# A change to a kernel

A Trainium2 kernel in raw Bass. Each change is traced through the code before it is run; then its result is given, and at the end why.

## The inputs

From the reference program:

~~~python
kernel_name = 'mk_xattn_ffn_d2_seqx_r4_5df01b'
~~~

The reference program's inputs, by name, type and shape:

~~~text
x: float32 [2, 1024, 256]
ctx_1024: float32 [2, 154, 256]
mask_SxS2_fk1: float32 [1024, 154]
L0_xattn_Wq: float32 [256, 256]
L0_xattn_bq: float32 [256]
L0_xattn_Wk: float32 [256, 256]
L0_xattn_bk: float32 [256]
L0_xattn_Wv: float32 [256, 256]
L0_xattn_bv: float32 [256]
L0_ffn_w_router: float32 [16, 256]
L0_ffn_gate_up_proj: float32 [16, 256, 1024]
L0_ffn_down_proj: float32 [16, 512, 256]
L0_ffn_w_gate: float32 [512, 256]
L0_ffn_w_up: float32 [512, 256]
L0_ffn_w_down: float32 [256, 512]
L1_xattn_fm_w: float32 [16, 16]
L1_xattn_fm_b: float32 [16]
L1_xattn_fc_w: float32 [256, 512]
L1_xattn_fc_b: float32 [256]
L1_ffn_centroids: float32 [64, 256]
L1_ffn_expert_biases: float32 [64]
L1_ffn_Ws_up: float32 [256, 128]
L1_ffn_Ws_down: float32 [128, 256]
L1_ffn_W_up: float32 [64, 256, 128]
L1_ffn_W_down: float32 [64, 128, 256]
~~~

## The kernel

This version passes the check below. Parts that the changes do not touch are left out, as marked.

~~~python
import math
from contextlib import ExitStack
import concourse.bass as bass
from concourse import mybir
F32 = mybir.dt.float32
F16 = mybir.dt.float16
I32 = mybir.dt.int32
U32 = mybir.dt.uint32
ALU = mybir.AluOpType
ACT = mybir.ActivationFunctionType
X_AXIS = mybir.AxisListType.X
P = 128
BANK = 512
LN_EPS = 1e-5
MASKED = -1000000000.0
def build(nc, x, ctxT, mask, WqT, bq, Wk, bk, Wv, bv, w_routerT, gate_up, down, w_gateT, w_upT, w_downT,
          fm_wT, fm_b, fc_wT, fc_b, centroidsT, expert_biases, Ws_up, Ws_down, W_up, W_down, out):
    TOK, D = x.shape
    NB, _, S2 = ctxT.shape
    NT = TOK // P
    TPB = NT // NB
    KC = D // P
    SL = S2 - P
# ... lines 24 to 28 left out
    TOP1 = 8
    HD = fm_b.shape[0]
    NH = D // HD
    FD = 2 * HD
    HG = P // FD
    NG = NH // HG
# ... lines 35 to 52 left out
    with ctx:
        def sb(name, shape, dt=F32):
            return ctx.enter_context(nc.sbuf_tensor(name, shape, dt))
# ... lines 56 to 92 left out
        for name, before in (("x1T_ps", "x0T_ps"), ("x1T", "x0T"), ("up1_ps", "eg0_ps"), ("h1", "sg0x"), ("h1T_ps", "eu0_ps"), ("h1T", "e0T"),
                             ("dn1_ps", "dn0"), ("y1_1", "y0")):
            LATER[name] = (before, NX0)
        def S(name):
            name = STEPS[name][0] if name in STEPS else name
            name = LATER[name][0] if name in LATER else name
            if name not in sems:
                sems[name] = ctx.enter_context(nc.semaphore(name))
            return sems[name]
        def nth(name, n):
            if name in LATER:
                return n + LATER[name][1]
            if name not in STEPS:
                return n
            _, step, steps = STEPS[name]
            return n * steps + (step - steps)
        def some(n):
            return not (isinstance(n, int) and n <= 0)
        X = sb("X", [P, NT, D])
        ident = sb("ident", [P, P])
# ... lines 113 to 119 left out
        neg_half = sb("neg_half", [P, NT])
        stats = sb("stats", [P, 6])
        mv_all = sb("mv_all", [P, NT, 2])
        rstd_all = sb("rstd_all", [P, NT])
        mv = sb("mv", [P, 2])
        var_eps = sb("var_eps", [P, 1])
        rstd = sb("rstd", [P, 1])
        small = sb("small", [P, 64])
        rank = sb("rank", [P, NT, E0])
        sel = sb("sel", [P, NT, E1], F16)
        weight = sb("weight", [P, NT, E1])
        sel_sum = sb("sel_sum", [P, E1], F16)
        tiles_of = sb("tiles_of", [P, 6])
        tiles16 = sb("tiles16", [P, 1 + P], F16)
# ... lines 134 to 145 left out
        slots8 = sb("slots8", [P, TOP1])
        slot1 = sb("slot1", [P, NT * TOP1], I32)
# ... lines 148 to 157 left out
        head_of = sb("head_of", [P, HG])
        log_scale = sb("log_scale", [P, 1])
        one_col = sb("one_col", [P, 1])
        den = sb("den", [P, 2 * HG])
# ... lines 162 to 171 left out
        nmax2 = sb("nmax2", [P, 2, HG])
# ... lines 173 to 197 left out
        cT = r(NB, KC, S2)
        cL = r(NB, KC, SL * HG)
        wk, wq, wv = r(KC, D), r(KC, D), r(KC, D)
        bkc, bqc, bvb = r(KC), r(KC), r(D)
        kT = r(NB, KC, S2)
        qk = r(NB, KC, S2)
        bqk = r(NB, S2)
        v0 = r(NB, 2, D)
        msk = r(TPB, S2)
        xn1, xn1T, s0, p0, p0T = r(D), r(KC, P), r(S2), r(2, P), r(2, P)
# ... lines 208 to 212 left out
        head_at = r(HG, SL)
# ... lines 214 to 218 left out
        LATE = 24
        r = carver(R, NUP + (E1 - LATE) * D)
        prob = r(2, S2 * HG)
# ... lines 222 to 228 stand in the diff
        fcb, ebb = q(D), q(E1)
        fm2, fmr, fmc, fmk = q(2, P), q(P), q(1), q(1)
        xn4T = q(KC, P)
# ... lines 232 to 236 left out
        sums1 = R[:, 0:SUMS * TOP1 * D].rearrange("p (n k d) -> p n k d", n=SUMS, k=TOP1)
        PS = ctx.enter_context(nc.psum_tensor("PS", [P, 8, BANK], F32))
        def bank(b):
            return PS[:, b, :]
# ... lines 241 to 255 left out
        def xn4(t):
            return pay[:, t % PAY, 0:D]
        def row(ap, t):
            return ap[:, bass.ts(t, 1), :].rearrange("p a d -> p (a d)")
        @block.sync
        def _(sp):
# ... lines 262 to 322 left out
            for i in range(PAY):
                sp.wait_ge(S(f"queued{i}"), 16 * TOP1 * (NT // PAY))
# ... lines 325 to 337 left out
            for t in range(NT):
                if t >= SUMS:
                    sp.wait_ge(S("final"), t - SUMS + 1)
                sp.dma_start(sums1[:, t % SUMS], routed1[DUMPS + t * P * TOP1:DUMPS + (t + 1) * P * TOP1, :].rearrange("(p k) d -> p k d", k=TOP1)).then_inc(S(f"sums_in{t % SUMS}"), 16)
# ... lines 342 to 365 left out
        def route_vector(dve, key, one_lo, one_hi, E, NX, per, L):
# ... lines 367 to 374 left out
            dve.tensor_scalar(tiles16[0:E, 1:1 + P], ones16[0:E, :], tiles_of[0:E, 1:2], None, ALU.mult).then_inc(S("tiles"), 1)
# ... lines 376 to 428 left out
        def _(pe):
# ... lines 430 to 557 left out
            pe.wait_ge(S("fmc"), 1)
            def context_features(b):
                if some(b):
                    pe.wait_ge(S("kbd"), NG * HG * b)
# ... lines 562 to 580 left out
            def x0_T(n, k):
# ... lines 582 to 586 left out
                for c in range(KC):
                    i = pe.transpose(bank(4 + p)[:, c * P:(c + 1) * P], g0[:, k, c * P:(c + 1) * P], ident[:, :])
# ... lines 589 to 611 left out
            def experts0(n):
                for k in range(RING):
# ... lines 614 to 616 left out
                    elif not (isinstance(n, int) and n == GROUPS0 - 1):
# ... lines 618 to 620 left out
                    elif not (isinstance(n, int) and n == 0):
# ... lines 622 to 624 left out
            pe.wait_ge(S("kbd"), NB * NG * HG)
            pe.wait_ge(S("vb"), NB)
            pe.wait_ge(S("vl"), NB)
            x0_T(0, 0)
            group_loop(pe, GROUPS0, experts0)
            expert_down0(GROUPS0 - 1, RING - 1)
            pe.wait_ge(S("y0"), NX0)
# ... lines 632 to 666 stand in the diff
                    if some((NG // 2) * t + g // 2):
                        pe.wait_ge(S("of"), (NG // 2) * t + g // 2)
                o = bank(6)[:, p * HG * VW:(p + 1) * HG * VW]
                pe.matmul(o, leftT[0:SL * HG, p, :], vl[0:SL * HG, b, HG * g:HG * (g + 1), :].rearrange("p h v -> p (h v)"), start=True, stop=True)
                for h in range(HG):
                    i = pe.matmul(o[:, h * VW:(h + 1) * VW], probT[:, p, h, :], vb[:, b, HG * g + h, :], start=False, stop=True, skip_group_check=True)
# ... lines 673 to 678 stand in the diff
            def project(t):
                pe.wait_ge(S("ofT"), t + 1)
                for g in range(NG):
                    i = pe.matmul(bank(7)[:, 0:D], ofT[:, g, :], fcw[:, g, :], start=(g == 0), stop=(g == NG - 1))
                i.then_inc(S("fc_ps"), 1)
            def xn4_T(t):
                pe.wait_ge(S("xn4"), nth("xn4", t + 1))
                for c in range(KC):
                    i = pe.transpose(bank(7)[:, c * P:(c + 1) * P], xn4(t)[:, c * P:(c + 1) * P], ident[:, :])
                i.then_inc(S("xn4T_ps"), 1)
            def logits1(t):
                pe.wait_ge(S("xn4T"), t + 1)
                for c in range(KC):
                    pe.matmul(bank(7)[:, 0:E1], xn4T[:, c, :], cen[:, c, :], start=(c == 0), stop=(c == KC - 1))
                for c in range(KC):
                    i = pe.matmul(bank(7)[:, E1:E1 + P], wsu[:, c, :], xn4T[:, c, :], start=(c == 0), stop=(c == KC - 1))
                i.then_inc(S("lg1_ps"), 1)
            def shared1(t):
                pe.wait_ge(S("sel1"), nth("sel1", t + 1))
                pe.wait_ge(S("aff"), t + 1)
                pe.matmul(bank(7)[:, 0:D], hs1T, wsd, start=True, stop=True).then_inc(S("ffn1_ps"), 1)
            def ranks1(t):
                if some(t):
                    pe.wait_ge(S("sel_sum1"), nth("sel_sum1", t))
# ... lines 703 to 763 stand in the diff
            pe.matmul(bank(1)[0:E1, 0:1], triinc[0:E1, 0:E1], tiles16[0:E1, 0:1], start=True, stop=True).then_inc(S("end1_ps"), 1)
            pe.wait_ge(S("active1"), nth("active1", 1))
            pe.matmul(bank(2)[:, 0:NX1], expert_rep[:, :], active1[0:E1, :], start=True, stop=True).then_inc(S("expert1_ps"), 1)
            pe.wait_ge(S("shift1"), nth("shift1", 1))
            pe.matmul(bank(0)[0:1, 0:NX1], tiles_of[0:E1, 3:4], active1[0:E1, :], start=True, stop=True).then_inc(S("row1_ps"), 1)
            def x1_T(j):
                k = j % RING
                pe.wait_ge(S(f"x1_in{k}"), nth(f"x1_in{k}", 16 * (j // RING + 1)))
                for c in range(KC):
                    i = pe.transpose(bank(j % 2)[:, c * P:(c + 1) * P], g1[:, k, c * P:(c + 1) * P], ident[:, :])
                i.then_inc(S("x1T_ps"), 1)
            def experts(at):
                _, e = nc.values_load_multi_w_load_instructions(expert_of[0:1, at:at + 4], engines=(pe.engine,), min_val=0, max_val=E1 - 1,
                                                                skip_runtime_bounds_check_because="the row names experts alone")
# ... lines 778 to 786 left out
            def h1_T(j):
# ... lines 788 to 790 left out
                pe.transpose(bank(4 + j % 2)[:, 0:P], h1[:, j % 4, :], ident[:, :]).then_inc(S("h1T_ps"), 1)
# ... lines 792 to 813 left out
        def _(act):
            for i in range(4):
                n = NT // 4
                act.dma_start(X[:, n * i:n * i + n, :], x_t[:, n * i:n * i + n, :]).then_inc(S("x_in"), 16)
            for b in range(NB):
                for m in range(KC):
                    act.wait_ge(S("qk_ps"), KC * b + m + 1)
                    act.activation(qk[:, b, m, :], bank(4 + 2 * b + m)[:, 0:S2], ACT.Copy, scale=QS).then_inc(S("qk"), 1)
            for b in range(NB):
                act.wait_ge(S("bqk_ps"), b + 1)
                act.activation(bqk[0:1, b, :], bank(b)[0:1, 0:S2], ACT.Copy, scale=QS).then_inc(S("bqk"), 1)
            def xn1_T(u):
# ... lines 826 to 828 left out
                act.activation(xn1T.rearrange("p c n -> p (c n)"), bank(0)[:, 0:D], ACT.Copy).then_inc(S("xn1T"), 1)
            def probs0(u):
# ... lines 831 to 835 left out
                act.activation(p0.rearrange("p c n -> p (c n)")[:, 0:S2], s0, ACT.Exp, bias=nm0[:, :], accum_out=rsum[:, :]).then_inc(S("p0"), 1)
            def probs0_T(u):
# ... lines 838 to 840 left out
                act.activation(p0T.rearrange("p c n -> p (c n)"), bank(2)[:, 0:2 * P], ACT.Copy).then_inc(S("p0T"), 1)
            def xn2_T(u):
# ... lines 843 to 845 left out
                act.activation(xn2T.rearrange("p c n -> p (c n)"), bank(4)[:, 0:D], ACT.Copy).then_inc(S("xn2T"), 1)
            def score0(t):
# ... lines 848 to 850 left out
                act.activation(sg_e[:, 0:1], best[:, 0:1], ACT.Exp, scale=-1.0).then_inc(S("sg0"), 1)
# ... lines 852 to 862 left out
            def ffn_and_next(t, coming=2):
# ... lines 864 to 867 left out
                if coming >= 2:
                    xn1_T(t + 2)
                    probs0(t + 2)
                if coming >= 1:
# ... lines 872 to 878 left out
            act.activation(fmc, bank(5)[:, 0:1], ACT.Copy).then_inc(S("fmc"), 1)
            act.wait_ge(S("fmc"), 1)
            act.wait_ge(S("log_scale"), 2)
            act.activation(fmk, fmc, ACT.Identity, bias=log_scale[:, :]).then_inc(S("fmk"), 1)
            act.wait_ge(S("fmk"), 1)
            act.wait_ge(S("setup1_zeroed"), 3)
            for b in range(NB):
                act.wait_ge(S("kf_ps"), b + 1)
                for g in range(NG):
                    for h in range(HG):
                        rows = slice(FD * h, FD * h + FD)
                        act.activation(kbd[rows, b, HG * g + h, :], bank(5 + g // 2)[rows, (g % 2) * S2:(g % 2 + 1) * S2], ACT.Exp,
                                       bias=fmk[rows, :]).then_inc(S("kbd"), 1)
                act.wait_ge(S("vf_ps"), b + 1)
                act.activation(vb[:, b, :, 0:FD], bank(7).rearrange("p (h f) -> p h f", h=NH), ACT.Exp).then_inc(S("vb"), 1)
                act.wait_ge(S("vl_ps"), b + 1)
                act.activation(vl[0:SL * HG, b, :, 0:FD], bank(1)[0:SL * HG, :].rearrange("p (h f) -> p h f", h=NH), ACT.Exp).then_inc(S("vl"), 1)
            def x0_T(n, k):
# ... lines 897 to 900 left out
                act.activation(x0T[:, k % 2].rearrange("p c n -> p (c n)"), bank(4 + k % 2)[:, 0:D], ACT.Copy).then_inc(S("x0T"), 1)
# ... lines 902 to 907 left out
            def experts0(n):
                for k in range(RING):
# ... lines 910 to 912 left out
                    elif not (isinstance(n, int) and n == GROUPS0 - 1):
                        x0_T(n + 1, 0)
            x0_T(0, 0)
# ... lines 916 to 927 stand in the diff
                    act.wait_ge(S("leftT_ps"), NG * t + g - 1)
                for h in range(HG):
                    src = bank(2 * (g % 2) + h // 2)[:, (h % 2) * S2:(h % 2 + 1) * S2]
                    i = act.activation(prob[:, g % 2].rearrange("p (k h) -> p h k", h=HG)[:, h, :], src, ACT.Exp, bias=nmax2[:, g % 2, h:h + 1])
                i.then_inc(S("prob"), 1)
            def probs1_T(t, g):
                act.wait_ge(S("leftT_ps"), NG * t + g + 1)
                if some(NG * t + g - 1):
                    act.wait_ge(S("o_ps"), NG * t + g - 1)
                act.activation(leftT[0:SL * HG, g % 2], bank(5)[0:SL * HG, 0:P], ACT.Copy).then_inc(S("leftT"), 1)
            def xn4_T(t):
                act.wait_ge(S("xn4T_ps"), nth("xn4T_ps", t + 1))
                act.activation(xn4T.rearrange("p c n -> p (c n)"), bank(7)[:, 0:D], ACT.Copy).then_inc(S("xn4T"), 1)
            def of_T(t):
                act.wait_ge(S("ofT_ps"), nth("ofT_ps", t + 1))
                if some(t):
                    act.wait_ge(S("fc_ps"), nth("fc_ps", t))
                act.activation(ofT.rearrange("p g n -> p (g n)"), bank(7), ACT.Copy).then_inc(S("ofT"), 1)
            def logits1(t):
                act.wait_ge(S("lg1_ps"), nth("lg1_ps", t + 1))
                if some(t):
# ... lines 949 to 983 stand in the diff
            def x1_T(j):
                act.wait_ge(S("x1T_ps"), nth("x1T_ps", j + 1))
                act.activation(x1T[:, j % 2].rearrange("p c n -> p (c n)"), bank(j % 2)[:, 0:D], ACT.Copy).then_inc(S("x1T"), 1)
# ... lines 987 to 991 left out
            def out_x1(j):
# ... lines 993 to 997 left out
                act.activation(y1[:, k], bank(6 + j % 2)[:, 0:D], ACT.Copy, scale=w_col[:, j % AHEAD:j % AHEAD + 1]).then_inc(S("y1_0"), 1)
# ... lines 999 to 1007 left out
            for t in range(NT):
                act.wait_ge(S("final"), t + 1)
                act.dma_start(out_t[t], X[:, t, :]).then_inc(S("out_stored"), 16)
        @block.vector
        def _(dve):
            dve.memset(ones16[:, :], 1.0).then_inc(S("dve_const"), 1)
            dve.memset(ones_row[:, :], 1.0).then_inc(S("dve_const"), 1)
            dve.memset(neg_half[:, :], -0.5).then_inc(S("neg_half"), 1)
            dve.memset(fm2, 0.0).then_inc(S("zeroed"), 1)
# ... lines 1017 to 1021 left out
            for t in range(NT):
                dve.bn_stats(weight[:, t, 0:6], X[:, t, :]).then_inc(S("stats1"), 1)
            for t in range(NT):
                dve.wait_ge(S("stats1"), t + 1)
                dve.bn_aggr(mv_all[:, t, :], weight[:, t, 0:6]).then_inc(S("mv1"), 1)
            dve.wait_ge(S("mv1"), NT)
            dve.tensor_scalar(rstd_all[:, :], mv_all[:, :, 1], LN_EPS, None, ALU.add).then_inc(S("var1"), 1)
            dve.wait_ge(S("dve_const"), 5)
            dve.wait_ge(S("ctx_in"), 16 * (NB + 6))
            for b in range(NB):
                for m in range(KC):
                    dve.wait_ge(S("kT_ps"), KC * b + m + 1)
                    dve.tensor_scalar(kT[:, b, m, :], bank(2 * b + m)[:, 0:S2], bkc[:, m:m + 1], None, ALU.add).then_inc(S("kT"), 1)
            for b in range(NB):
                dve.wait_ge(S("v_ps"), b + 1)
                dve.tensor_tensor(v0[:, b, 0, :], bank(2 + b)[:, 0:D], bvb, ALU.add).then_inc(S("v0"), 1)
            for b in range(NB):
                dve.wait_ge(S("v_ps"), NB + b + 1)
                dve.tensor_tensor(v0[0:SL, b, 1, :], bank(4 + b)[0:SL, 0:D], bvb[0:SL, :], ALU.add).then_inc(S("v0"), 1)
            dve.wait_ge(S("rstd1"), 1)
            dve.wait_ge(S("mask_in"), 16)
            def norm1(u):
                if some(u):
                    dve.wait_ge(S("xn1T_ps"), nth("xn1T_ps", u))
                dve.tensor_scalar(xn1, row(X, u), row(mv_all, u)[:, 0:1], rstd_all[:, bass.ts(u, 1)], ALU.subtract, ALU.mult).then_inc(S("xn1"), 1)
            def softmax0(u, m):
# ... lines 1048 to 1050 left out
                dve.scalar_tensor_tensor(s0, row(msk, m), MASKED, bank(1)[:, 0:S2], ALU.mult, ALU.add).then_inc(S("s0"), 1)
                dve.wait_ge(S("s0"), nth("s0", u + 1))
                dve.tensor_reduce(nm0[:, :], s0, X_AXIS, ALU.max, negate=True).then_inc(S("nm0"), 1)
            def residual1(u):
# ... lines 1055 to 1058 left out
                dve.scalar_tensor_tensor(row(X, u), bank(3)[:, 0:D], rinv[:, :], row(X, u), ALU.mult, ALU.add).then_inc(S("x1"), 1)
                dve.wait_ge(S("x1"), nth("x1", u + 1))
                dve.sem_inc(S("waited_dve"), 1)
                norm_stats(u, "2")
            def norm_stats(t, name):
                dve.bn_stats(stats[:, :], row(X, t)).then_inc(S("stats" + name), 1)
                dve.wait_ge(S("stats" + name), nth("stats" + name, t + 1))
                dve.sem_inc(S("waited_dve"), 1)
                dve.bn_aggr(mv[:, :], stats[:, :]).then_inc(S("mv" + name), 1)
                dve.wait_ge(S("mv" + name), nth("mv" + name, t + 1))
                dve.tensor_scalar(var_eps[:, :], mv[:, 1:2], LN_EPS, None, ALU.add).then_inc(S("var" + name), 1)
            def norm_apply(t, name, dst):
                dve.wait_ge(S("rstd" + name), t + 1)
                dve.tensor_scalar(dst, row(X, t), mv[:, 0:1], rstd[:, :], ALU.subtract, ALU.mult).then_inc(S("xn" + name), 1)
# ... lines 1073 to 1076 left out
            def router0(t):
# ... lines 1078 to 1084 left out
                dve.sem_inc(S("waited_dve"), 1)
                dve.max(best[:, :], lg[:, 0:E0]).then_inc(S("best0"), 1)
                dve.wait_ge(S("best0"), nth("best0", t + 1))
                dve.sem_inc(S("waited_dve"), 1)
# ... lines 1089 to 1092 left out
                dve.tensor_scalar(row(sel, t)[:, 0:E0], iota16[:, 0:E0], small[:, 0:1], None, ALU.is_equal).then_inc(S("sel0"), 1)
                dve.wait_ge(S("sg0"), nth("sg0", t + 1))
                dve.tensor_scalar(sg_d[:, 0:1], sg_e[:, 0:1], 1.0, None, ALU.add).then_inc(S("sgd0"), 1)
# ... lines 1096 to 1100 left out
                dve.tensor_scalar(xs0, xn2, sg_d[:, 1:2], None, ALU.mult).then_inc(S("xs0"), 1)
            def ranks0(t):
                dve.wait_ge(S("rank0_ps"), nth("rank0_ps", t + 1))
                dve.tensor_copy(row(rank, t)[:, 0:E0], bank(7)[:, 0:E0]).then_inc(S("rank0"), 1)
                dve.tensor_tensor(sel_sum[:, 0:E0], sel_sum[:, 0:E0], row(sel, t)[:, 0:E0], ALU.add).then_inc(S("sel_sum0"), 1)
            def gated0(t):
                dve.wait_ge(S("th0"), nth("th0", t + 1))
                dve.scalar_tensor_tensor(a0, th0, 1.0, bank(5), ALU.add, ALU.mult).then_inc(S("ha0"), 1)
            def hidden0(t):
# ... lines 1110 to 1113 left out
                dve.scalar_tensor_tensor(h0.rearrange("p c n -> p (c n)"), a0, 0.5, bank(6), ALU.mult, ALU.mult).then_inc(S("h0"), 1)
            def shared0(t):
                dve.wait_ge(S("ffn0_ps"), nth("ffn0_ps", t + 1))
                dve.tensor_tensor(row(X, t), row(X, t), bank(7)[:, 0:D], ALU.add).then_inc(S("x1s"), 1)
# ... lines 1118 to 1124 left out
            dve.tensor_reduce(head_of[:, :], head_at, X_AXIS, ALU.add).then_inc(S("head_of"), 1)
# ... lines 1126 to 1147 left out
            dve.sem_inc(S("sel_total"), 1)
# ... lines 1149 to 1153 left out
            dve.tensor_scalar(fmrv[:, :, 1, :], fmrv[:, :, 1, :], -1.0, None, ALU.mult).then_inc(S("fm_row"), 1)
            for b in range(NB):
                for c in range(KC):
                    dst = cL[:, b, c, :].rearrange("p (k h) -> p k h", h=HG)
                    dve.tensor_copy(dst, cT[:, b, c, P:S2].unsqueeze(2).broadcast_to([P, SL, HG])).then_inc(S("cL"), 1)
            route_vector(dve, key0, one_lo0, one_hi0, E0, NX0, 1, 0)
            dve.wait_ge(S("kbd"), NB * NG * HG)
            dve.wait_ge(S("vb"), NB)
            for b in range(NB):
                dve.wait_ge(S("vl"), b + 1)
                for h in range(HG):
                    dve.wait_ge(S("head_of"), 1)
                    own = vl[0:SL * HG, b, :, :].rearrange("p (g h) v -> p g h v", h=HG)[:, :, h, :]
                    dve.tensor_scalar(own, own, head_of[0:SL * HG, h:h + 1], None, ALU.mult).then_inc(S("vl_own"), 1)
            dve.wait_ge(S("vl_own"), NB * HG)
            dve.sem_inc(S("setup1_done"), 1)
            def hidden_x0(n, k):
# ... lines 1171 to 1176 left out
                dve.tensor_tensor(e0T[:, p].rearrange("p c n -> p (c n)"), sg0[:, p], bank(2 + p), ALU.mult).then_inc(S("e0T"), 1)
# ... lines 1178 to 1183 left out
            def experts0(n):
                for k in range(RING):
# ... lines 1186 to 1188 left out
                    elif not (isinstance(n, int) and n == 0):
# ... lines 1190 to 1192 left out
            def residual2(u):
                dve.wait_ge(S("yg"), 16 * (u + 1))
                dve.tensor_tensor(row(X, u), row(X, u), yg, ALU.add).then_inc(S("x2"), 1)
                dve.wait_ge(S("x2"), nth("x2", u + 1))
                dve.sem_inc(S("waited_dve"), 1)
                norm_stats(u, "3")
            def norm3(u):
                if some(u):
                    dve.wait_ge(S("xn3T_ps"), nth("xn3T_ps", u))
                norm_apply(u, "3", xn3)
                dve.wait_ge(S("xn3"), nth("xn3", u + 1))
                dve.tensor_tensor(row(X, u), row(X, u), fcb, ALU.add).then_inc(S("x2b"), 1)
            def softmax1(t, g):
                dve.wait_ge(S("s1_ps"), NG * t + g + 1)
                if some(NG * t + g - 1):
                    dve.wait_ge(S("prob"), NG * t + g - 1)
                src = PS[:, 2 * (g % 2):2 * (g % 2) + 2, 0:2 * S2].rearrange("p b (h k) -> p b h k", h=2)
                dve.tensor_reduce(nmax2[:, g % 2, :].rearrange("p (b h) -> p b h", b=2), src, X_AXIS, ALU.max, negate=True).then_inc(S("nmax"), 1)
            def probs1_T(t, g):
                dve.wait_ge(S("probT_ps"), NG * t + g + 1)
                if some(NG * t + g - 1):
                    dve.wait_ge(S("o_ps"), NG * t + g - 1)
                dve.tensor_copy(probT[:, g % 2].rearrange("p h n -> p (h n)"), bank(4)).then_inc(S("probT"), 1)
            def heads(t, g):
                half = g // 2
                dve.wait_ge(S("o_ps"), NG * t + g + 1)
                if some((NG // 2) * t + half):
                    dve.wait_ge(S("of"), (NG // 2) * t + half)
                o = bank(6)[:, 0:2 * HG * VW].rearrange("p (h v) -> p h v", v=VW)
                dve.reciprocal(den[:, :], o[:, :, FD]).then_inc(S("den"), 1)
                dve.wait_ge(S("den"), (NG // 2) * t + half + 1)
                if half == 0:
                    if some(t):
                        dve.wait_ge(S("ofT_ps"), nth("ofT_ps", t))
                dve.tensor_tensor(of[:, 2 * HG * half:2 * HG * (half + 1), :], o[:, :, 0:FD], den[:, :].unsqueeze(2).broadcast_to([P, 2 * HG, FD]), ALU.mult).then_inc(S("of"), 1)
            def residual3(t):
                dve.wait_ge(S("fc_ps"), nth("fc_ps", t + 1))
                dve.wait_ge(S("x2b"), nth("x2b", t + 1))
                dve.tensor_tensor(row(X, t), row(X, t), bank(7)[:, 0:D], ALU.add).then_inc(S("x3"), 1)
                dve.wait_ge(S("x3"), nth("x3", t + 1))
                dve.sem_inc(S("waited_dve"), 1)
                norm_stats(t, "4")
            def norm4(t):
                if t >= PAY:
                    dve.wait_ge(S(f"queued{t % PAY}"), 16 * TOP1 * (t // PAY))
                norm_apply(t, "4", xn4(t))
            def router1(t):
                dve.wait_ge(S("lg1_ps"), nth("lg1_ps", t + 1))
                dve.wait_ge(S("th1"), t + 1)
                dve.wait_ge(S("aff"), t + 1)
                if some(t):
                    dve.wait_ge(S("ffn1_ps"), nth("ffn1_ps", t))
                dve.scalar_tensor_tensor(hs1T, th1, 1.0, bank(7)[:, E1:E1 + P], ALU.add, ALU.mult).then_inc(S("hs1"), 1)
                if some(t):
                    dve.wait_ge(S("sel1"), nth("sel1", t))
                dve.tensor_tensor(lg2[:, :], bank(7)[:, 0:E1], ebb, ALU.add).then_inc(S("biased"), 1)
                dve.wait_ge(S("biased"), nth("biased", t + 1))
                dve.sem_inc(S("waited_dve"), 1)
                dve.max(best[:, :], lg2[:, :]).then_inc(S("best1"), 1)
                dve.wait_ge(S("best1"), nth("best1", t + 1))
                dve.sem_inc(S("waited_dve"), 1)
                dve.match_replace(small[:, :], best[:, :], lg2[:, :], -3.0e38).then_inc(S("rep1"), 1)
                dve.wait_ge(S("rep1"), nth("rep1", t + 1))
                dve.tensor_tensor(row(sel, t), small[:, :], lg2[:, :], ALU.not_equal).then_inc(S("sel1"), 1)
                s = t % PAY
                dve.tensor_scalar(pay[:, s, D:D + E1], row(weight, t), 1.0, None, ALU.add).then_inc(S("sig_d1"), 1)
                dve.wait_ge(S("sel1"), nth("sel1", t + 1))
                dve.tensor_tensor_scan(pay[:, s, D + E1:XW].bitcast(I32), row(sel, t), row(sel, t), place0[:, t:t + 1], ALU.add, ALU.max).then_inc(S("place1"), 1)
                dve.wait_ge(S("sig_d1"), nth("sig_d1", t + 1))
                dve.reciprocal(pay[:, s, D:D + E1], pay[:, s, D:D + E1]).then_inc(S("sig1"), 1)
            def back_end1(t):
                dve.wait_ge(S("rank1_ps"), nth("rank1_ps", t + 1))
                dve.scalar_tensor_tensor(row(X, t), bank(7)[:, 0:D], 0.5, row(X, t), ALU.mult, ALU.add).then_inc(S("x3s"), 1)
                if some(t):
                    dve.wait_ge(S("slots1"), nth("slots1", t))
                dve.tensor_tensor(keys1[:, :], bank(7)[:, D:D + E1], row(sel, t), ALU.mult).then_inc(S("key1"), 1)
                dve.tensor_tensor(sel_sum[:, :], sel_sum[:, :], row(sel, t), ALU.add).then_inc(S("sel_sum1"), 1)
                dve.wait_ge(S("key1"), nth("key1", t + 1))
# ... lines 1271 to 1301 stand in the diff
            dve.wait_ge(S("sums_zeroed"), 1)
            residual2(0)
            norm3(0)
            residual2(1)
# ... lines 1306 to 1314 stand in the diff
            norm4(t)
            router1(t)
            back_end1(t)
            dve.wait_ge(S("sel_sum1"), nth("sel_sum1", NT))
            dve.wait_ge(S("x3s"), NT)
            dve.sem_inc(S("attention1_done"), 1)
            dve.sem_inc(S("sel_total"), 1)
# ... lines 1322 to 1327 left out
            dve.tensor_scalar(small[0:E1, 0:NT], step128[0:E1, :], count, 0.0, ALU.is_lt, ALU.add, accum_out=ntiles).then_inc(S("ntiles1"), 1)
# ... lines 1329 to 1331 left out
            dve.tensor_tensor(start, bank(1)[0:E1, 0:1], ntiles, ALU.subtract).then_inc(S("start1"), 1)
# ... lines 1333 to 1335 left out
            dve.scalar_tensor_tensor(active1[0:E1, :], iota16[0:E1, :], bank(1)[0:E1, 0:1], began1[0:E1, :], ALU.is_lt, ALU.mult).then_inc(S("active1"), 1)
            dve.tensor_tensor(origin, region0[:, :], count, ALU.add).then_inc(S("origin1"), 1)
            step("origin1")
            dve.scalar_tensor_tensor(first, bank(1)[0:E1, 0:1], -float(P), origin, ALU.mult, ALU.add).then_inc(S("first1"), 1)
            step("first1")
            dve.tensor_scalar(shift, first, FAR + P, None, ALU.add).then_inc(S("shift1"), 1)
            step("row1_ps")
            dve.tensor_tensor(row_at[0:1, :], bank(0)[0:1, 0:NX1], pos1[:, :], ALU.add).then_inc(S("row1"), 1)
# ... lines 1344 to 1347 left out
            dve.tensor_scalar(weight[:, :, :], weight[:, :, :], 1.0, None, ALU.add).then_inc(S("w_exp1"), 1)
# ... lines 1349 to 1351 left out
            dve.tensor_tensor(weight[:, :, :], weight[:, :, :], sel[:, :, :], ALU.mult).then_inc(S("w_sel"), 1)
            dve.wait_ge(S("w_sel"), nth("w_sel", 1))
            dve.tensor_reduce(rstd_all[:, :], weight[:, :, :], X_AXIS, ALU.add).then_inc(S("w_sum"), 1)
            dve.wait_ge(S("w_sum"), nth("w_sum", 1))
            dve.tensor_scalar(rstd_all[:, :], rstd_all[:, :], 1e-8, None, ALU.add).then_inc(S("w_sume"), 1)
# ... lines 1357 to 1371 left out
            def out_x1(j):
# ... lines 1373 to 1377 left out
                dve.tensor_scalar(y1[:, k], bank(6 + j % 2)[:, 0:D], w_col[:, j % AHEAD:j % AHEAD + 1], None, ALU.mult).then_inc(S("y1_1"), 1)
            for j in range(NX1 + 4):
                if j < NX1:
                    if j % RING == 0:
                        _, e = nc.values_load_multi_w_load_instructions(expert_of[0:1, j:j + RING], engines=(dve.engine,), min_val=0, max_val=E1 - 1,
                                                                        skip_runtime_bounds_check_because="the row names experts alone")
# ... lines 1384 to 1388 left out
            for t in range(NT):
                dve.wait_ge(S(f"sums_in{t % SUMS}"), nth(f"sums_in{t % SUMS}", 16 * (t // SUMS + 1)))
                part = sums1[:, t % SUMS]
                for i, k in enumerate((TOP1 // 2, TOP1 // 4, TOP1 // 8)):
                    dve.tensor_tensor(part[:, 0:k], part[:, 0:k], part[:, k:2 * k], ALU.add).then_inc(S("summed"), 1)
                    dve.wait_ge(S("summed"), 3 * t + i + 1)
                dve.scalar_tensor_tensor(X[:, t, :], part[:, 0], rstd_all[:, t:t + 1], X[:, t, :], ALU.mult, ALU.add).then_inc(S("final"), 1)
        @block.gpsimd
        def _(pool):
            pool.memset(ident[:, :], 0.0).then_inc(S("pool_const"), 1)
# ... lines 1399 to 1402 left out
            pool.affine_select(out=head_at, in_=head_at, compare_op=ALU.not_equal, fill=1.0, base=0, pattern=[[-1, HG], [-HG, SL]], channel_multiplier=1).then_inc(S("pool_const"), 1)
            pool.affine_select(out=ident[:, :], in_=ident[:, :], compare_op=ALU.not_equal, fill=1.0, base=0, pattern=[[-1, P]], channel_multiplier=1).then_inc(S("pool_const"), 1)
# ... lines 1405 to 1410 left out
            pool.sem_inc(S("consts"), 1)
# ... lines 1412 to 1415 left out
            pool.iota(place0[:, :], pattern=[[P * TOP1, NT]], base=DUMPS - 1, channel_multiplier=TOP1, allow_small_or_imprecise_dtypes=True).then_inc(S("pool_const1"), 1)
# ... lines 1417 to 1422 left out
            pool.sem_inc(S("consts1"), 1)
# ... lines 1424 to 1427 left out
            pool.wait_ge(S("neg_half"), 1)
            pool.wait_ge(S("var1"), 1)
            pool.tensor_tensor(out=rstd_all[:, :], in0=rstd_all[:, :], in1=neg_half[:, :], op=ALU.pow).then_inc(S("rstd1"), 1)
            def power(name, t):
                pool.wait_ge(S("var" + name), nth("var" + name, t + 1))
                pool.tensor_tensor(out=rstd[:, :], in0=var_eps[:, :], in1=neg_half[:, 0:1], op=ALU.pow).then_inc(S("rstd" + name), 1)
            pool.memset(kbd, 0.0).then_inc(S("setup1_zeroed"), 1)
            power("2", 0)
            with pool.Fori(1, NT, 1) as t:
                power("2", t)
            def gathers(i, L, src, dst, before):
                for s in range(2):
# ... lines 1440 to 1445 left out
                    for k in range(RING):
                        if some(n * RING + k - RING + 1):
                            pool.wait_ge(S(f"x{L}T_ps"), n * RING + k - RING + 1)
                        pool.sem_inc(S("waited_pool"), 1)
# ... lines 1450 to 1458 left out
            def gather_y0(u):
                if some(u):
                    pool.wait_ge(S("x2"), nth("x2", u))
                pool.indirect_dma_start(out=yg, out_offset=None, in_=routed0, in_offset=bass.IndirectOffsetOnAxis(ap=slot_i[:, u:u + 1], axis=0)).then_inc(S("yg"), 16)
            def queue_rows(t, at, count):
                pool.wait_ge(S("slot1"), nth("slot1", t + 1))
                pool.wait_ge(S("sig1"), nth("sig1", t + 1))
                for k in range(at, at + count):
                    pool.indirect_dma_start(out=queue1, out_offset=bass.IndirectOffsetOnAxis(ap=slot1[:, t * TOP1 + k:t * TOP1 + k + 1], axis=0),
                                            in_=pay[:, t % PAY, :], in_offset=None).then_inc(S(f"queued{t % PAY}"), 16)
            gather_y0(0)
            power("3", 0)
# ... lines 1471 to 1487 stand in the diff
                pool.wait_ge(S(f"y1_{j % 2}"), nth(f"y1_{j % 2}", j // 2 + 1))
                pool.sem_inc(S("waited_pool"), 1)
                pool.indirect_dma_start(out=routed1, out_offset=bass.IndirectOffsetOnAxis(ap=idx_y[:, a:a + 1], axis=0),
# ... lines 1491 to 1524 left out
~~~

## The check

Each version is built for the chip and then run in the instruction-level simulator with its race detector on. The run must end, and the outputs must be finite and agree with the reference within bounds. A version can fail by a data race, a semaphore race, a deadlock, NaN or inf, wrong values, a read of memory that it has not written, or a refusal by the build. The simulator fills memory that was never written with NaN and refuses most reads of bytes that still belong to an earlier tile. The race detector takes semaphore waits and drains, with what follows from them, as order. Queue order serves between TensorE's matmuls and transposes, except in the row-tile case below; on another engine it does not order a compute instruction's write after an earlier compute instruction's read, whatever the distance. It also counts as data races, when nothing orders them, two engines on one PSUM bank and 32-partition quadrant, reads included; two matmuls from different row tiles of one tiling mode into one bank and quadrant; and two Pool instructions in which different Q7 cores both read or both write the same 16 partitions, the cores being counted from each operand's start partition. A wait on an engine's compute instruction covers its earlier compute instructions. Most reads of SBUF or PSUM bytes last written under another tensor's name are refused, padding included.

## Change 1, to the kernel above

~~~diff
--- before.py
+++ after.py
@@ -222,7 +222,7 @@
         probT, leftT = r(2, HG, P), r(2, P)
         of, ofT = r(NH, FD), r(NG, P)
         th1, hs1T = r(P), r(P)
-        yg, xn3, xn3T, qf = r(D), r(D), r(KC, P), r(NG, P)
+        yg, xn3, xn3T, qf = r(D), r(D), r(KC, P), r(2, NG, P)
         q = carver(Q)
         kbd, vb, vl = q(NB, NH, S2), q(NB, NH, VW), q(NB, NH, VW)
         fcw, wsu, wsd, cen = q(NG, D), q(KC, F1), q(D), q(KC, E1)
@@ -632,35 +632,49 @@
             pe.wait_ge(S("small1_in"), 16 * 6)
             def xn3_T(u):
                 pe.wait_ge(S("xn3"), nth("xn3", u + 1))
+                if u >= 2:
+                    pe.wait_ge(S("leftT"), NG * (u - 1))
+                elif u == 1:
+                    pe.wait_ge(S("qf"), 1)
                 for c in range(KC):
-                    i = pe.transpose(bank(7)[:, c * P:(c + 1) * P], xn3[:, c * P:(c + 1) * P], ident[:, :])
+                    i = pe.transpose(bank(5)[:, c * P:(c + 1) * P], xn3[:, c * P:(c + 1) * P], ident[:, :])
                 i.then_inc(S("xn3T_ps"), 1)
             def features(u):
                 pe.wait_ge(S("xn3T"), u + 1)
+                if u >= 1:
+                    pe.wait_ge(S("leftT"), NG * (u - 1) + 1)
                 for g in range(NG):
-                    i = pe.matmul(bank(7)[:, g * P:(g + 1) * P], fm2[:, g % 2, :], xn3T[:, g // 2, :], start=True, stop=True)
+                    i = pe.matmul(bank(5)[:, g * P:(g + 1) * P], fm2[:, g % 2, :], xn3T[:, g // 2, :], start=True, stop=True)
                 i.then_inc(S("qf_ps"), 1)
-            def scores1(t, g, b):
+            def scores1(t, g):
                 s = 2 * (g % 2)
+                b = t // TPB
                 pe.wait_ge(S("qf"), t + 1)
                 if some(NG * t + g - 1):
                     pe.wait_ge(S("prob"), NG * t + g - 1)
-                for h in range(HG):
-                    i = pe.matmul(bank(s + h // 2)[:, (h % 2) * S2:(h % 2 + 1) * S2], qf[:, g, :], kbd[:, b, HG * g + h, :], start=True, stop=True)
+                for h in (0, 2, 1, 3):
+                    own = slice(P // 2 * (h // 2), P // 2 * (h // 2) + P // 2)
+                    i = pe.matmul(bank(s + h // 2)[:, (h % 2) * S2:(h % 2 + 1) * S2], qf[own, t % 2, g, :], kbd[own, b, HG * g + h, :], start=True, stop=True)
                 i.then_inc(S("s1_ps"), 1)
             def probs1_T(t, g):
                 p = g % 2
-                pe.wait_ge(S("prob"), NG * t + g + 1)
-                if some(NG * t + g):
-                    pe.wait_ge(S("probT"), NG * t + g)
+                n = NG * t + g
+                pe.wait_ge(S("prob"), n + 1)
+                if n:
+                    pe.wait_ge(S("probT"), n)
                 for h in range(HG):
                     i = pe.transpose(bank(4)[:, h * P:(h + 1) * P], prob[:, p].rearrange("p (k h) -> p h k", h=HG)[:, h, 0:P], ident[:, :])
                 i.then_inc(S("probT_ps"), 1)
-                if some(NG * t + g):
-                    pe.wait_ge(S("leftT"), NG * t + g)
+                if n:
+                    pe.wait_ge(S("leftT"), n)
+                if g == 0 and t + 1 < NT:
+                    pe.wait_ge(S("xn3T"), t + 2)
+                if g == 1 and t + 1 < NT:
+                    pe.wait_ge(S("qf"), t + 2)
                 pe.transpose(bank(5)[0:SL * HG, 0:P], prob[:, p, P * HG:S2 * HG], ident[:, :]).then_inc(S("leftT_ps"), 1)
-            def attend1(t, g, b):
+            def attend1(t, g):
                 p = g % 2
+                b = t // TPB
                 pe.wait_ge(S("leftT"), NG * t + g + 1)
                 pe.wait_ge(S("probT"), NG * t + g + 1)
                 if g % 2 == 0:
@@ -673,6 +687,9 @@
                 i.then_inc(S("o_ps"), 1)
             def of_T(t):
                 pe.wait_ge(S("of"), (NG // 2) * (t + 1))
+                if t:
+                    pe.wait_ge(S("x3s"), t)
+                    pe.wait_ge(S("key1"), nth("key1", t))
                 for g in range(NG):
                     i = pe.transpose(bank(7)[:, g * P:(g + 1) * P], of[:, HG * g:HG * (g + 1), :].rearrange("p h f -> p (h f)"), ident[:, :])
                 i.then_inc(S("ofT_ps"), 1)
@@ -703,61 +720,53 @@
                 pe.matmul(bank(7)[:, D:D + E1], tri[:, :], row(sel, t), start=True, stop=False)
                 pe.matmul(bank(7)[:, D:D + E1], ones16[:, :], sel_sum[:, :], start=False, stop=False)
                 pe.matmul(bank(7)[:, D:D + E1], key_l[:, :], key_r[:, :], start=False, stop=True).then_inc(S("rank1_ps"), 1)
-            def back_end1(t):
-                shared1(t)
-                ranks1(t)
-            def attention1(t, b, b_next, behind=2, coming=True):
-                scores1(t, 2, b)
-                scores1(t, 3, b)
-                if behind >= 2:
-                    back_end1(t - 2)
-                attend1(t, 0, b)
-                if behind >= 2:
-                    pe.wait_ge(S("x3s"), t - 1)
-                    pe.wait_ge(S("key1"), nth("key1", t - 1))
-                if coming:
-                    xn3_T(t + 1)
+            def attention1(t):
+                probs1_T(t, 0)
+                scores1(t, 2)
+                if t >= 2:
+                    shared1(t - 2)
+                    ranks1(t - 2)
+                if t + 1 < NT:
+                    features(t + 1)
+                attend1(t, 0)
+                if t >= 1:
+                    of_T(t - 1)
                 probs1_T(t, 1)
-                if coming:
-                    features(t + 1)
-                attend1(t, 1, b)
-                if behind:
-                    if coming:
-                        pe.wait_ge(S("qf"), t + 2)
-                    of_T(t - 1)
+                scores1(t, 3)
+                if t >= 1:
+                    project(t - 1)
+                attend1(t, 1)
                 probs1_T(t, 2)
-                if coming:
-                    scores1(t + 1, 0, b_next)
-                if behind:
-                    project(t - 1)
-                attend1(t, 2, b)
+                if t + 1 < NT:
+                    scores1(t + 1, 0)
+                attend1(t, 2)
+                if t >= 1:
+                    xn4_T(t - 1)
                 probs1_T(t, 3)
-                if coming:
-                    scores1(t + 1, 1, b_next)
-                if behind:
-                    xn4_T(t - 1)
-                attend1(t, 3, b)
-                if behind:
+                if t + 1 < NT:
+                    scores1(t + 1, 1)
+                if t >= 1:
                     logits1(t - 1)
-                if coming:
-                    probs1_T(t + 1, 0)
+                attend1(t, 3)
+                if t + 2 < NT:
+                    xn3_T(t + 2)
             xn3_T(0)
             features(0)
-            scores1(0, 0, 0)
-            scores1(0, 1, 0)
-            probs1_T(0, 0)
+            xn3_T(1)
+            scores1(0, 0)
+            scores1(0, 1)
             pe.wait_ge(S("consts1"), 1)
             for t in range(NT):
-                attention1(t, t // TPB, min(t + 1, NT - 1) // TPB, behind=min(t, 2), coming=(t + 1 < NT))
+                attention1(t)
             t = NT - 1
-            back_end1(t - 1)
-            pe.wait_ge(S("x3s"), t)
-            pe.wait_ge(S("key1"), nth("key1", t))
+            shared1(t - 1)
+            ranks1(t - 1)
             of_T(t)
             project(t)
             xn4_T(t)
             logits1(t)
-            back_end1(t)
+            shared1(t)
+            ranks1(t)
             pe.wait_ge(S("sel_total"), 2)
             pe.matmul(bank(0)[0:E1, 0:1], sel_sum[:, 0:E1], ones16[:, 0:1], start=True, stop=True).then_inc(S("count1_ps"), 1)
             pe.wait_ge(S("tiles1"), nth("tiles1", 1))
@@ -916,12 +925,14 @@
             group_loop(act, GROUPS0, experts0)
             def xn3_T(u):
                 act.wait_ge(S("xn3T_ps"), nth("xn3T_ps", u + 1))
-                act.activation(xn3T.rearrange("p c n -> p (c n)"), bank(7)[:, 0:D], ACT.Copy).then_inc(S("xn3T"), 1)
+                if u:
+                    act.wait_ge(S("qf_ps"), nth("qf_ps", u))
+                act.activation(xn3T.rearrange("p c n -> p (c n)"), bank(5)[:, 0:D], ACT.Copy).then_inc(S("xn3T"), 1)
             def features(u):
                 act.wait_ge(S("qf_ps"), nth("qf_ps", u + 1))
-                if some(u):
-                    act.wait_ge(S("s1_ps"), NG * u)
-                act.activation(qf.rearrange("p g n -> p (g n)"), bank(7), ACT.Exp, bias=fmc).then_inc(S("qf"), 1)
+                if u >= 2:
+                    act.wait_ge(S("s1_ps"), NG * (u - 1))
+                act.activation(qf[:, u % 2].rearrange("p g n -> p (g n)"), bank(5), ACT.Exp, bias=fmc).then_inc(S("qf"), 1)
             def probs1(t, g):
                 act.wait_ge(S("nmax"), NG * t + g + 1)
                 if some(NG * t + g - 1):
@@ -949,35 +960,33 @@
                     act.wait_ge(S("hs1"), nth("hs1", t))
                 act.activation(th1, bank(7)[:, E1:E1 + P], ACT.Tanh, scale=0.5).then_inc(S("th1"), 1)
                 act.activation(row(weight, t), bank(7)[:, 0:E1], ACT.Exp, scale=-1.0).then_inc(S("aff"), 1)
-            def attention1(t, behind=True, coming=True):
+            def attention1(t):
+                if t + 1 < NT:
+                    xn3_T(t + 1)
+                probs1_T(t, 0)
                 probs1(t, 2)
-                if coming:
-                    xn3_T(t + 1)
+                if t + 1 < NT:
+                    features(t + 1)
+                if t >= 1:
+                    of_T(t - 1)
                 probs1_T(t, 1)
-                if coming:
-                    features(t + 1)
                 probs1(t, 3)
-                if behind:
-                    of_T(t - 1)
                 probs1_T(t, 2)
-                if coming:
+                if t + 1 < NT:
                     probs1(t + 1, 0)
+                if t >= 1:
+                    xn4_T(t - 1)
                 probs1_T(t, 3)
-                if behind:
-                    xn4_T(t - 1)
-                if coming:
+                if t >= 1:
+                    logits1(t - 1)
+                if t + 1 < NT:
                     probs1(t + 1, 1)
-                if behind:
-                    logits1(t - 1)
-                if coming:
-                    probs1_T(t + 1, 0)
             xn3_T(0)
             features(0)
             probs1(0, 0)
             probs1(0, 1)
-            probs1_T(0, 0)
             for t in range(NT):
-                attention1(t, behind=(t > 0), coming=(t + 1 < NT))
+                attention1(t)
             of_T(NT - 1)
             xn4_T(NT - 1)
             logits1(NT - 1)
@@ -1271,31 +1280,31 @@
                 dve.max(slots8[:, :], keys1[:, :]).then_inc(S("slots1"), 1)
                 dve.wait_ge(S("slots1"), nth("slots1", t + 1))
                 dve.tensor_scalar(slot1[:, t * TOP1:(t + 1) * TOP1], slots8[:, :], -1.0, None, ALU.add).then_inc(S("slot1"), 1)
-            def attention1(t, behind=2, coming=2):
+            def attention1(t):
+                if t >= 1:
+                    heads(t - 1, 3)
+                probs1_T(t, 0)
                 softmax1(t, 2)
-                softmax1(t, 3)
-                if behind >= 2:
+                if t >= 2:
                     back_end1(t - 2)
-                if coming >= 2:
+                if t + 2 < NT:
                     residual2(t + 2)
                 probs1_T(t, 1)
-                if coming >= 2:
-                    norm3(t + 2)
+                softmax1(t, 3)
+                if t >= 1:
+                    residual3(t - 1)
                 heads(t, 1)
                 probs1_T(t, 2)
-                if coming >= 1:
+                if t + 1 < NT:
                     softmax1(t + 1, 0)
-                if behind:
-                    residual3(t - 1)
+                if t >= 1:
+                    norm4(t - 1)
                 probs1_T(t, 3)
-                if behind:
-                    norm4(t - 1)
-                if coming >= 1:
+                if t + 1 < NT:
                     softmax1(t + 1, 1)
-                heads(t, 3)
-                if coming >= 1:
-                    probs1_T(t + 1, 0)
-                if behind:
+                if t + 2 < NT:
+                    norm3(t + 2)
+                if t >= 1:
                     router1(t - 1)
             dve.wait_ge(S("small1_in"), 16 * 6)
             dve.memset(sel_sum[:, :], 0.0).then_inc(S("sums_zeroed"), 1)
@@ -1306,9 +1315,9 @@
             norm3(1)
             softmax1(0, 0)
             softmax1(0, 1)
-            probs1_T(0, 0)
             for t in range(NT):
-                attention1(t, behind=min(t, 2), coming=min(2, NT - 1 - t))
+                attention1(t)
+            heads(NT - 1, 3)
             t = NT - 1
             back_end1(t - 1)
             residual3(t)
@@ -1471,17 +1480,17 @@
             gather_y0(1)
             power("3", 1)
             gather_y0(2)
-            for t in range(NT + 2):
+            for t in range(NT + 3):
+                if t >= 3:
+                    queue_rows(t - 3, 0, 3)
                 if t + 2 < NT:
                     power("3", t + 2)
                 if t + 3 < NT:
                     gather_y0(t + 3)
-                if t >= 2:
-                    queue_rows(t - 2, 0, 3)
                 if 1 <= t <= NT:
                     power("4", t - 1)
-                if t >= 2:
-                    queue_rows(t - 2, 3, TOP1 - 3)
+                if t >= 3:
+                    queue_rows(t - 3, 3, TOP1 - 3)
             for j in range(NX1):
                 k, a = j % RING, j % AHEAD
                 pool.wait_ge(S("idx_y"), nth("idx_y", j + 1))
~~~

### Trace

1. Hunks in order.
- `qf` goes from `r(NG, P)` to `r(2, NG, P)`: one more NG*P slab in R.
- PE `xn3_T` and `features` move from bank 7 to bank 5, with new waits on `leftT` and `qf`. `scores1` uses 64-row halves of `qf` and `kbd`. `probs1_T` gains waits on `xn3T` and `qf`.
- PE `of_T` takes over the `x3s` and `key1` waits. PE `attention1` is reordered.
- ACT `xn3_T` and `features` read bank 5, with waits on `qf_ps` and `s1_ps`. ACT `attention1` is reordered.
- DVE `attention1` is reordered: `heads(t-1, 3)` opens it, and `norm3(t + 2)` moves from after `probs1_T(t, 1)` to near the end.
- Pool: `queue_rows` runs three trips behind instead of two.

2. `qf` space. With NG=4 and P=128 in fp32, the growth is 2048 bytes per partition. The sizes that R must hold are left out, so no total can be formed. Slot use: `features(u)` for u>=2 waits `s1_ps >= NG*(u-1)`. For u=2 that is 4, so all of tile 0's scores are done before slot 0 is rewritten. This closes.

3. Bank 5. The PE order is X(0), F(0), X(1), L(0,0), F(1), L(0,1), L(0,2), L(0,3), X(2), L(1,0), F(2), L(1,1).
- F(0) waits `xn3T>=1`. X(1) waits `qf>=1`. L(0,0) waits `xn3T>=2`.
- F(1) waits `leftT >= NG*0+1 = 1`. L(0,1) waits `leftT>=1` and `qf>=2`.
- L(0,2) and L(0,3) wait `leftT>=2` and `>=3`. X(2) waits `leftT>=4`. L(1,0) waits `xn3T>=3`. F(2) waits `leftT>=5`.
- On the last trip there is no X or F, and each L waits `leftT>=n`.
Every write follows ACT's read of the preceding contents, so the bank is clean.

4. Do the half-height score matmuls lose terms or collide across row tiles? The head rows are `FD*h` to `FD*h+FD`, and the 4-head loop gives FD=32. Heads 0 and 1 lie in rows 0-63, and heads 2 and 3 in rows 64-127. The other rows of `kbd` are zero by `pool.memset(kbd, 0.0)`, so the sums are unchanged. `bank(s + h // 2)` sends rows 0-63 to banks 0 and 2, and rows 64-127 to banks 1 and 3. The two row tiles never share a bank, which is what the Trainium skill's PSUM page asks. Both operands start on the same partition. Reuse of a bank pair waits `prob >= NG*t+g-1`. For scores(1,0) that is 3, which is prob(0,2) done, and it follows `nmax`. This closes.

5. Is there a deadlock? On the first trip, ACT does X(0), F(0), prob(0,0), prob(0,1), X(1), L(0,0). PE supplies each before it needs the answer: X(1) stands before scores(0,0), and L(0,0) needs `prob>=1` and `xn3T>=2`.
- F(1) needs `leftT>=1`. L(0,1) needs `qf>=2`, and ACT issues features(1) after prob(0,2), whose scores PE issued before F(1).
- attend(0,2) waits `of>=1`, from heads(0,1), which needs `o_ps>=2`, already issued.
- X(2) waits `xn3>=3`, from norm3(2), which follows softmax1(1,1) on DVE. PE issued scores(1,1) earlier.
On trip t=1, attend(1,0) waits `of>=2`, and heads(0,3) is DVE's first act. of_T(0), project(0), residual3(0), norm4(0) and xn4_T(0) run in a chain without a loop. No cycle shows.

6. Bank 7 now holds only tile work: shared, ranks, `of_T`, project, `xn4_T`, logits. `of_T(t-1)` waits `x3s>=t-1` and `key1`, which are back_end1(t-2)'s reads. project waits `ofT`. `xn4_T` waits `xn4`, which comes after residual3's read. This closes.

7. Pool lag. At trip 3, `queue_rows(0, 0, 3)` waits slot1 of tile 0, written by back_end1(0) in DVE's attention1(2). Pool's trip 2 has already given power3(4) and gather_y0(5). No cycle shows. `range(NT + 3)` ends with t-3=NT-1, so all tiles are queued.

8. The moved `norm3`. `norm_stats` writes the shared single buffers `stats`, `mv` and `var_eps` for both "3" and "4", and `power` writes the shared `rstd`: `in0=var_eps[:, :]`, `out=rstd[:, :]`. In the old order, norm3(t+2) ran before residual3(t-1), and its `dve.wait_ge(S("rstd" + name), t + 1)` proved that Pool had read `var_eps`. In the new order at t=1:
- residual2(3) writes `var_eps` and raises `var3`;
- probs1_T(1,1), softmax1(1,3);
- residual3(0) calls `norm_stats(0, "4")`, which writes `mv` and then `var_eps`;
- heads(1,1), norm4(0), and only later norm3(3).

9. Does anything order Pool's power("3", 3) read of `var_eps` before DVE's "4" write? DVE's waits in between are `probT_ps`, `probT`'s `o_ps` wait, `s1_ps`, `prob`, `fc_ps>=1`, `x2b>=1`, `x3`, `stats4` and `mv4`. `fc_ps` comes from project(0), which waits `ofT`, hence `of`, from tile 0's attention. The PE work waited on belongs to tiles 0 and 1, and xn3_T(3) stands at the end of PE's trip 1. Nothing there follows from `rstd3>=4`. Pool waits only `var3>=4`, which orders its read after the first write, not before the second. So the read and the overwrite are unordered: a data race on `var_eps`, provided NT is at least 4. The load in four parts of `NT // 4` tiles supports that. At t=0 no residual3 runs, so the first meeting is at t=1.

10. The same overlap also corrupts values. norm3(3) reads `mv[:, 0:1]`, which now holds tile 0's "4" mean. It reads `rstd` after norm4(0) waited for rstd4, which Pool's power("4", 0) wrote over the "3" result. Tile 3 would be normalised with tile 0's statistics. That is certain on any schedule.

11. Weighing. The bank 5 chain, the row halves and the reordered waits hold. The fault is the `norm3` move across `residual3` and `norm4` with one `mv`/`var_eps`/`rstd` set. The unordered Pool read against the DVE write is met during the run on trip t=1, before outputs are compared. The forecast is a data race on `var_eps`, with wrong values behind it.

Verdict before the run: it fails with a data race (chance of passing: 3 in 100).

### Result

The version failed with a data race.

~~~text
RaceCondition: Single-core race (core 0)
WRITE(var_eps) without proper synchronization with prior op READ(var_eps) which is Pool instruction #91, but this WRITE is only synchronized with Pool instructions through #89.
Prior Instruction I-22061 :  PL TensorTensor wait:S[norm3_steps]>=22 out=[dt.float32@rstd_set:[[1, 128], [1, 1]]] in=[dt.float32@var_eps_set:[[1, 128], [1, 1]], dt.float32@neg_half_set:[[16, 128], [1, 1]]] op=AluOpType.pow  update:S[rstd3]++1
Current Instruction I-15839 : DVE TensorScalarPtr wait:S[norm4_steps]>=3 out=[dt.float32@var_eps_set:[[1, 128], [1, 1]]] in=[dt.float32@mv_set+1:[[2, 128], [1, 1]], 0.00001] op0=AluOpType.add reverse0=False op1=AluOpType.bypass reverse1=False apply_transpose=False is_tensor_scalar_addr=False is_scalar_tensor_tensor=False is_tensor_tensor_scan=False negate_second_output=False  update:S[norm4_steps]++1
~~~

## Trying a fix

Steps 8 and 9 found it. Pool #91, at `norm3_steps>=22`, is power("3", 3) reading `var_eps`. The DVE write at `norm4_steps>=3` is tile 0's "4", synchronized with Pool only through #89. `norm3` must precede `residual3`, restoring its `rstd3` wait and curing step 10.

~~~diff
--- before.py
+++ after.py
@@ -1292,4 +1292,6 @@
                 probs1_T(t, 1)
                 softmax1(t, 3)
+                if t + 2 < NT:
+                    norm3(t + 2)
                 if t >= 1:
                     residual3(t - 1)
@@ -1303,6 +1305,4 @@
                 if t + 1 < NT:
                     softmax1(t + 1, 1)
-                if t + 2 < NT:
-                    norm3(t + 2)
                 if t >= 1:
                     router1(t - 1)
~~~

`norm3(t + 2)` now waits for `rstd3` and uses `mv` and `rstd` before `residual3(t - 1)` starts the "4" set. Its `xn3T_ps` wait needs PE's X(t+1), issued one trip earlier, and Pool's power("3", t + 2) precedes power("4", t - 1), so no cycle arises. No buffer or count changes. What remains is a fault hidden behind the first, in left-out lines such as the later expert stage. Chance of passing: 85 in 100.

The patched version passed the check.

The run confirms that the fault is gone and nothing else failed; the patched version was not run on a chip. The patch cures the fault: `norm3(t + 2)` again waits for Pool and uses its own statistics before `residual3(t - 1)` overwrites them. It gives up the late place of `norm3`, one part of the DVE reordering. Scratch of its own for "4" would be another place to mend.

## Why change 1 failed

The deciding rule is the message's: an overwrite must be ordered after the other engine's read of the same bytes. In the kernel before change 1, `norm_apply`'s `dve.wait_ge(S("rstd" + name), t + 1)` inside `norm3` gave that order.

A chip would be harmed too (not run). By the code's DVE order, `norm3(3)` reads `mv` after tile 0's statistics replaced it. The Trainium skill's architecture page calls unsynchronised access by two engines a real hazard.

The trace in hindsight. The forecast was right. Steps 8 and 9 decided it.

The result settles step 9's doubt about NT: the read for the fourth tile happened, so that tile exists. The patched version, which keeps bank 5, the 64-row halves, the later `queue_rows` and the rest of the reordering, bears out steps 2 to 7 in the simulator, including the R space that step 2 left open because the limit is left out. No run tested those hunks alone.

Step 10's second fault, `norm3(3)` reading overwritten `mv` and `rstd`, follows from printed order but was never reached in a run. The patched version does not have it: `norm3(t + 2)` reads both before `residual3(t - 1)` and `norm4(t - 1)` run.

To carry over. When a reordering moves the last use of a single-buffered scratch set past another routine that writes the same set, check that some wait or drain, or what follows from one, still orders the other engine's read before that write, and that the moved use still reads its own values.
